# A change to a kernel

A Trainium2 kernel in Tile. Each change is traced through the code before it is run; then its result is given, and at the end why.

## The inputs

The reference program's inputs, by name, type and shape:

~~~text
L0_attn_x: float32 [4, 2048, 256]
L0_attn_in_proj_w: float32 [1024, 256]
L0_attn_conv_w: float32 [512, 1, 4]
L0_attn_conv_b: float32 [512]
L0_attn_x_proj_w: float32 [96, 512]
L0_attn_dt_proj_w: float32 [512, 64]
L0_attn_dt_proj_b: float32 [512]
L0_attn_A_log: float32 [512, 16]
L0_attn_out_proj_w: float32 [256, 512]
L0_ffn_Wg_DN: float32 [256, 8]
L0_ffn_Wl1_ND2H: float32 [8, 256, 1024]
L0_ffn_Wl2_NHD: float32 [8, 512, 256]
L0_c: float32 [4, 256]
L0_wmod: float32 [256, 1536]
~~~

## The kernel

This version passes the check below.

~~~python
from contextlib import ExitStack
import numpy as np
import concourse.bacc as bacc
import concourse.bass as bass
import concourse.tile as tile
from concourse import mybir
from concourse._compat import with_exitstack
from concourse.bass_utils import run_bass_kernel_spmd
F32 = mybir.dt.float32
I32 = mybir.dt.int32
AF = mybir.ActivationFunctionType
ALU = mybir.AluOpType
AX = mybir.AxisListType
P = 128
B, L, D = 4, 2048, 256
DI = 512
NS = 16
RK = 64
NE = 8
NR = NE - 1
H = 512
HC = H // P
T = 512
NT = T // P
NCH = L // T
KD = D // P
G = DI // P
NQ = 4
NJ = 4
EPS = 1e-5
@with_exitstack
def tile_block(ctx: ExitStack, tc: tile.TileContext, x, wi_t, conv_w, conv_b, xp_t, dt_t, a_log, wo_t,
               wg, w1, w2, c_t, wmod, out):
    nc = tc.nc
    mul, add, sub = ALU.mult, ALU.add, ALU.subtract
    NC = B * NCH
    groups = []
    for b in range(B):
        groups.append((b * NCH, NCH))
    GT = NCH * NT
    CAP = GT * P
    CAPP = CAP + P
    NTG = GT + NR - 1
    const = ctx.enter_context(tc.tile_pool(name="const", bufs=1))
    io = ctx.enter_context(tc.tile_pool(name="io", bufs=2))
    wk = ctx.enter_context(tc.tile_pool(name="wk", bufs=2))
    drm = ctx.enter_context(tc.tile_pool(name="drm", bufs=2, space=bass.MemoryType.DRAM))
    pmm = ctx.enter_context(tc.tile_pool(name="pmm", bufs=3, space=bass.MemoryType.PSUM))
    pda = ctx.enter_context(tc.tile_pool(name="pda", bufs=2, space=bass.MemoryType.PSUM))
    py = ctx.enter_context(tc.tile_pool(name="py", bufs=1, space=bass.MemoryType.PSUM))
    def mm_tile(name):
        return pmm.tile([P, 512], F32, tag="mm", name=name)
    ident = const.tile([P, P], F32, name="ident")
    nc.vector.memset(ident, 1.0)
    nc.gpsimd.affine_select(ident, ident, pattern=[[-1, P]], compare_op=ALU.is_equal, fill=0.0, base=0,
                            channel_multiplier=1)
    ones = const.tile([P, P], F32, name="ones")
    nc.vector.memset(ones, 1.0)
    tri = const.tile([P, P], F32, name="tri")
    nc.gpsimd.affine_select(tri, ones, pattern=[[1, P]], compare_op=ALU.is_gt, fill=0.0, base=0,
                            channel_multiplier=-1)
    ssum = const.tile([P, 32], F32, name="ssum")
    nc.vector.reduce_sum(ssum, ident.rearrange("p (n d) -> p d n", n=4), axis=AX.X)
    prio = const.tile([P, NR], F32, name="prio")
    ebase = const.tile([P, NR], F32, name="ebase")
    for i in range(NR):
        nc.vector.memset(prio[:, i : i + 1], float(NR - i))
        nc.vector.memset(ebase[:, i : i + 1], float(i * CAPP))
    tstep = const.tile([P, GT], F32, name="tstep")
    for i in range(GT):
        nc.vector.memset(tstep[:, i : i + 1], float(i * P))
    slot = const.tile([P, NTG], F32, name="slot")
    for i in range(NTG):
        nc.vector.memset(slot[:, i : i + 1], float(i))
    mhalf = const.tile([P, NT], F32, name="mhalf")
    nc.vector.memset(mhalf, -0.5)
    zero = const.tile([P, D], F32, name="zero")
    nc.vector.memset(zero, 0.0)
    a_sb = const.tile([P, G, NQ, NJ], F32, name="a_sb")
    nc.sync.dma_start(a_sb.rearrange("p g q j -> p (g q j)"), a_log)
    nc.scalar.activation(a_sb, a_sb, AF.Exp)
    nc.vector.tensor_scalar_mul(a_sb, a_sb, -1.0)
    cw = const.tile([P, G, 4], F32, name="cw")
    nc.sync.dma_start(cw, conv_w)
    cb = const.tile([P, G], F32, name="cb")
    nc.sync.dma_start(cb, conv_b)
    wi = const.tile([P, KD, 2 * DI], F32, name="wi")
    nc.sync.dma_start(wi, wi_t.rearrange("(k p) m -> p k m", p=P))
    xp = const.tile([P, G, 96], F32, name="xp")
    nc.sync.dma_start(xp, xp_t.rearrange("(g p) m -> p g m", p=P))
    nc.vector.tensor_scalar_mul(xp[:, :, 0:RK], xp[:, :, 0:RK], 0.5)
    nc.vector.tensor_scalar_mul(xp[:, :, RK : RK + NS], xp[:, :, RK : RK + NS], 0.25)
    nc.vector.tensor_scalar_mul(xp[:, :, RK + NS :], xp[:, :, RK + NS :], 0.5)
    dtw = const.tile([RK + 1, DI], F32, name="dtw")
    nc.sync.dma_start(dtw, dt_t)
    dts = const.tile([RK + 1, T], F32, name="dts")
    nc.vector.memset(dts[RK : RK + 1, :], 1.0)
    wgs = const.tile([P, KD, NE], F32, name="wgs")
    nc.sync.dma_start(wgs, wg.rearrange("(k p) n -> p k n", p=P))
    halo = const.tile([P, G, 3], F32, name="halo")
    hst = const.tile([P, G, NQ, NJ], F32, name="hst")
    wog = const.tile([P, G, D], F32, name="wog")
    cs = const.tile([P, KD, B], F32, name="cs")
    nc.sync.dma_start(cs, c_t.rearrange("(k p) b -> p k b", p=P))
    cth = const.tile([P, KD, B], F32, name="cth")
    nc.scalar.activation(cth, cs, AF.Tanh, scale=0.5)
    nc.vector.scalar_tensor_tensor(cth, cth, 1.0, cs, op0=add, op1=mul)
    nc.vector.tensor_scalar_mul(cth, cth, 0.5)
    modt = const.tile([P, 4, KD, B], F32, name="modt")
    gdr = drm.tile([2, B, D], F32, name="gdr", bufs=1)
    for mi, part in enumerate((0, 1, 3, 4)):
        wm = io.tile([P, 1024], F32, tag="xt", name=f"wm{part}").rearrange("p (k m) -> p k m", k=4)[:, 0:KD, :]
        nc.sync.dma_start(wm, wmod[:, part * D : (part + 1) * D].rearrange("(k p) m -> p k m", p=P))
        ps = mm_tile(f"psmod{part}")
        for h in range(KD):
            for k in range(KD):
                nc.tensor.matmul(ps[:, h * B : (h + 1) * B], wm[:, k, h * P : (h + 1) * P], cth[:, k, :],
                                 start=k == 0, stop=k == KD - 1)
        nc.vector.tensor_scalar_add(modt[:, mi].rearrange("p k b -> p (k b)"), ps[:, 0 : KD * B],
                                    1.0 if part in (1, 4) else 0.0)
    for gi, part in enumerate((2, 5)):
        wm = io.tile([P, 1024], F32, tag="xt", name=f"wm{part}").rearrange("p (k m) -> p k m", k=4)[:, 0:KD, :]
        nc.sync.dma_start(wm, wmod[:, part * D : (part + 1) * D].rearrange("(k p) m -> p k m", p=P))
        ps = mm_tile(f"psg{part}")[0:B, 0:D]
        for k in range(KD):
            nc.tensor.matmul(ps, cth[:, k, :], wm[:, k, :], start=k == 0, stop=k == KD - 1)
        gt = wk.tile([P, 512], F32, tag="th", name=f"gt{part}")[0:B, 0:D]
        nc.vector.tensor_scalar(gt, ps, 0.0, 2.0, op0=ALU.is_ge, op1=mul)
        gm = wk.tile([P, 512], F32, tag="q", name=f"gm{part}", bufs=3)[0:B, 0:D]
        nc.vector.tensor_copy(gm, ps)
        nc.vector.scalar_tensor_tensor(gm, gm, -1.0, gm, op0=mul, op1=ALU.max)
        nc.vector.tensor_scalar_max(gm, gm, 0.25)
        nc.vector.scalar_tensor_tensor(gm, gt, -1.0, gm, op0=add, op1=mul)
        nc.sync.dma_start(gdr[gi], gm)
    w1s = const.tile([P, KD, 2 * H], F32, name="w1s")
    w2s = const.tile([P, HC, D], F32, name="w2s")
    nc.sync.dma_start(w1s, w1[NR].rearrange("(k p) m -> p k m", p=P))
    nc.sync.dma_start(w2s, w2[NR].rearrange("(h p) d -> p h d", p=P))
    gb = {}
    def norm(xt, n, inplace):
        st6 = wk.tile([P, NT, 6], F32, tag="st6", name=f"st6{n}")
        mv = wk.tile([P, NT, 2], F32, tag="mv", name=f"mv{n}")
        rs = wk.tile([P, NT], F32, tag="rs", name=f"rs{n}")
        xh = xt if inplace else io.tile([P, NT, D], F32, tag="xt", name=f"xh{n}")
        for t in range(NT):
            nc.vector.bn_stats(st6[:, t, :], xt[:, t, :])
            nc.vector.bn_aggr(mv[:, t, :], st6[:, t, :])
        nc.vector.tensor_scalar_add(rs, mv[:, :, 1], EPS)
        nc.gpsimd.tensor_tensor(rs, rs, mhalf, op=ALU.pow)
        for t in range(NT):
            nc.vector.tensor_scalar(xh[:, t, :], xt[:, t, :], mv[:, t, 0:1], rs[:, t : t + 1], op0=sub, op1=mul)
        return xh
    def modulate(xh, which, b, n, tag):
        hf = wk.tile([P, KD, T], F32, tag=tag, name=f"hf{n}", bufs=1)
        for k in range(KD):
            pt = mm_tile(f"pt{n}_{k}")
            for t in range(NT):
                nc.tensor.transpose(pt[:, t * P : (t + 1) * P], xh[:, t, k * P : (k + 1) * P], ident)
            nc.scalar.activation(hf[:, k, :], pt, AF.Identity, scale=modt[:, which + 1, k, b : b + 1],
                                 bias=modt[:, which, k, b : b + 1])
        return hf
    def in_proj(ps, col, s):
        for k in range(KD):
            nc.tensor.matmul(ps, wi[:, k, col : col + P], s["h1"][:, k, :], start=k == 0, stop=k == KD - 1)
    def phase_a(c, s):
        b, ci = divmod(c, NCH)
        r0 = c * T
        def a_norm():
            if ci == 0:
                nc.vector.memset(halo, 0.0)
            xt = io.tile([P, NT, D], F32, tag="xt", name=f"xt{c}")
            nc.sync.dma_start(xt, x[r0 : r0 + T, :].rearrange("(t p) d -> p t d", p=P))
            s["h1"] = modulate(norm(xt, f"a{c}", True), 0, b, f"a{c}", "h1")
            s["u"] = wk.tile([P, G, T], F32, tag="u", name=f"u{c}", bufs=1)
            s["r2"] = wk.tile([P, G, T], F32, tag="r2", name=f"r2{c}", bufs=1)
        def a_conv(g):
            def f():
                ps = mm_tile(f"xs{c}_{g}")
                in_proj(ps, g * P, s)
                xs = wk.tile([P, T + 3], F32, tag="xs", name=f"xs_{c}_{g}", bufs=1)
                nc.gpsimd.tensor_copy(xs[:, 0:3], halo[:, g, :])
                nc.scalar.activation(xs[:, 3:], ps, AF.Copy)
                nc.gpsimd.tensor_copy(halo[:, g, :], xs[:, T:])
                xc = wk.tile([P, T], F32, tag="xc", name=f"xc{c}_{g}")
                nc.scalar.activation(xc, ps, AF.Identity, scale=cw[:, g, 3:4], bias=cb[:, g : g + 1])
                for k in (2, 1, 0):
                    nc.vector.scalar_tensor_tensor(xc, xs[:, k : k + T], cw[:, g, k : k + 1], xc, op0=mul, op1=add)
                th = wk.tile([P, T], F32, tag="tha", name=f"tha{c}_{g}", bufs=1)
                nc.scalar.activation(th, xc, AF.Tanh, scale=0.5)
                nc.vector.scalar_tensor_tensor(s["u"][:, g, :], th, 1.0, xc, op0=add, op1=mul)
            return f
        def a_res(g):
            def f():
                ps = mm_tile(f"res{c}_{g}")
                in_proj(ps, DI + g * P, s)
                th = wk.tile([P, T], F32, tag="tha", name=f"thr{c}_{g}", bufs=1)
                nc.scalar.activation(th, ps, AF.Tanh, scale=0.5)
                nc.vector.scalar_tensor_tensor(s["r2"][:, g, :], th, 1.0, ps, op0=add, op1=mul)
            return f
        def a_xproj():
            u = s["u"]
            ps = mm_tile(f"xp{c}")
            for g in range(G):
                nc.tensor.matmul(ps[0:96, :], xp[:, g, :], u[:, g, :], start=g == 0, stop=g == G - 1)
            nc.scalar.activation(dts[0:RK, :], ps[0:RK, :], AF.Copy)
            bc = wk.tile([P, T], F32, tag="xc", name=f"bc{c}")
            nc.scalar.activation(bc[RK:96, :], ps[RK:96, :], AF.Copy)
            bcd = drm.tile([2 * NS, T], F32, tag="bcd", name=f"bcd{c}")
            nc.sync.dma_start(bcd, bc[RK:96, :])
            for nm, o in (("br", 0), ("cr", NS)):
                t_ = wk.tile([P, NQ, T], F32, tag=nm, name=f"{nm}{c}", bufs=1)
                s[nm] = t_
                for n4 in range(4):
                    nc.sync.dma_start(
                        t_[n4 * 32 : (n4 + 1) * 32],
                        bcd[o : o + NS, :].rearrange("(q n) t -> n q t", n=4)[n4 : n4 + 1].to_broadcast([32, NQ, T]))
        def a_dt():
            u = s["u"]
            dd = drm.tile([DI, T], F32, tag="dd", name=f"dd{c}")
            du = drm.tile([DI, T], F32, tag="du", name=f"du{c}")
            dl = wk.tile([P, G, T], F32, tag="dl", name=f"dl{c}", bufs=1)
            ab = wk.tile([P, G, T], F32, tag="ab", name=f"ab{c}", bufs=1)
            for g in range(G):
                ps = mm_tile(f"dt{c}_{g}")
                nc.tensor.matmul(ps, dtw[:, g * P : (g + 1) * P], dts, start=True, stop=True)
                nc.scalar.activation(ab[:, g, :], ps, AF.Abs)
                nc.scalar.activation(dl[:, g, :], ps, AF.Relu)
            nc.scalar.activation(ab, ab, AF.Exp, scale=-1.0)
            nc.scalar.activation(ab, ab, AF.Ln, bias=1.0)
            nc.gpsimd.tensor_tensor(dl, dl, ab, op=add)
            nc.sync.dma_start(dd.rearrange("(g p) t -> p g t", p=P), dl)
            nc.gpsimd.tensor_tensor(u, dl, u, op=mul)
            nc.sync.dma_start(du.rearrange("(g p) t -> p g t", p=P), u)
            s["dd"], s["du"] = dd, du
        return ([(a_norm, 2)] + [(a_conv(g), 1) for g in range(G)] + [(a_xproj, 1), (a_dt, 2)]
                + [(a_res(g), 1) for g in range(G)])
    def phase_b(c, s):
        b, ci = divmod(c, NCH)
        def load(g, jp):
            for nm in ("dd", "du"):
                t_ = wk.tile([P, 2, T], F32, tag="r" + nm, name=f"r{nm}{c}_{g}_{jp}", bufs=3)
                r0 = g * P + jp * 64
                src = s[nm][r0 : r0 + 64, :].rearrange("(j d) t -> d j t", j=2)
                for n4 in range(4):
                    nc.sync.dma_start(t_[n4 * 32 : (n4 + 1) * 32], src)
                s["r" + nm, g, jp] = t_
        def unit(g, q):
            def f():
                if q == 0:
                    if g == 0:
                        s["yg"] = wk.tile([P, G, T], F32, tag="yg", name=f"yg{c}", bufs=1)
                        load(0, 0)
                        load(0, 1)
                    s["y"] = py.tile([P, T], F32, tag="y", name=f"y{c}_{g}")
                hts = []
                for jp in range(2):
                    rd, ru = s["rdd", g, jp], s["rdu", g, jp]
                    hs = wk.tile([P, 2, T], F32, tag="hs", name=f"hs{c}_{g}_{q}_{jp}", bufs=4)
                    nc.gpsimd.tensor_tensor(hs, ru, s["br"][:, q, None, :].to_broadcast([P, 2, T]), op=mul)
                    da = pda.tile([P, 2, T], F32, tag="da", name=f"da{c}_{g}_{q}_{jp}")
                    for jj in range(2):
                        j = jp * 2 + jj
                        nc.scalar.activation(da[:, jj, :], rd[:, jj, :], AF.Exp, scale=a_sb[:, g, q, j : j + 1])
                    for jj in range(2):
                        j = jp * 2 + jj
                        nc.vector.tensor_tensor_scan(da[:, jj, :], da[:, jj, :], hs[:, jj, :],
                                                     0.0 if ci == 0 else hst[:, g, q, j : j + 1], op0=mul, op1=add)
                    if ci + 1 < NCH:
                        nc.vector.tensor_copy(hst[:, g, q, jp * 2 : jp * 2 + 2], da[:, :, T - 1])
                    nc.vector.tensor_tensor(hs, da, s["cr"][:, q, None, :].to_broadcast([P, 2, T]), op=mul)
                    hts.append(hs)
                    if q == 3 and g + 1 < G:
                        load(g + 1, jp)
                for j in range(NJ):
                    nc.tensor.matmul(s["y"][32 * j : 32 * (j + 1), :], ssum, hts[j // 2][:, j % 2, :], start=q == 0,
                                     stop=q == NQ - 1, tile_position=(0, 32 * j))
            return f
        def gate(g):
            def f():
                nc.vector.tensor_tensor(s["yg"][:, g, :], s["y"], s["r2"][:, g, :], op=mul)
            return f
        st = []
        for g in range(G):
            st += [(unit(g, q), 1) for q in range(NQ)] + [(gate(g), 0.1)]
        return st
    def phase_c(c, s, gr):
        b, ci = divmod(c, NCH)
        gi = c - gr["c0"]
        def c_out():
            if ci == 0:
                ga = wk.tile([P, D], F32, tag="ga", name=f"ga{b}", bufs=1)
                nc.sync.dma_start(ga, gdr[0, b : b + 1, :].to_broadcast([P, D]))
                gb[b] = wk.tile([P, D], F32, tag="gb", name=f"gb{b}", bufs=2)
                nc.sync.dma_start(gb[b], gdr[1, b : b + 1, :].to_broadcast([P, D]))
                st = io.tile([P, G, D], F32, tag="xt", name=f"wo{c}")
                nc.sync.dma_start(st, wo_t.rearrange("(g p) d -> p g d", p=P))
                nc.gpsimd.tensor_tensor(st, st, ga[:, None, :].to_broadcast([P, G, D]), op=mul)
                nc.gpsimd.tensor_scalar(wog, st, 0.5, None, op0=mul)
            xr = io.tile([P, NT, D], F32, tag="xt", name=f"xr{c}")
            nc.sync.dma_start(xr, x[c * T : (c + 1) * T, :].rearrange("(t p) d -> p t d", p=P))
            for tp in range(NT // 2):
                ps = mm_tile(f"po{c}_{tp}").rearrange("p (t d) -> p t d", t=2)
                for t in range(2):
                    for g in range(G):
                        tt = tp * 2 + t
                        nc.tensor.matmul(ps[:, t, :], s["yg"][:, g, tt * P : (tt + 1) * P], wog[:, g, :],
                                         start=g == 0, stop=g == G - 1)
                nc.vector.tensor_tensor(xr[:, tp * 2 : tp * 2 + 2, :], ps, xr[:, tp * 2 : tp * 2 + 2, :], op=add)
            s["x1"] = xr
        def c_norm():
            xh = norm(s["x1"], f"c{c}", False)
            s["xh"] = xh
            s["h2"] = modulate(xh, 2, b, f"c{c}", "h2")
        def c_gate():
            if gi == 0:
                gr["sorted"] = drm.tile([NR * CAPP, D], F32, tag="srt", name=f"srt{c}")
                gr["ro"] = drm.tile([NTG * P, D], F32, tag="ro", name=f"ro{c}")
                gr["part"] = drm.tile([CAP, D], F32, tag="part", name=f"part{c}")
                gr["pos"] = wk.tile([P, GT], F32, tag="pos", name=f"pos{c}")
                gr["posi"] = wk.tile([P, GT], I32, tag="posi", name=f"posi{c}")
                gr["oh"] = wk.tile([P, GT, NR], F32, tag="oh", name=f"oh{c}")
                gr["g"] = wk.tile([P, GT], F32, tag="gw", name=f"gw{c}")
                gr["cnt"] = wk.tile([P, NR], F32, tag="cnt", name=f"cnt{c}")
                nc.vector.tensor_copy(gr["cnt"], ebase)
            ps = mm_tile(f"pg{c}")[:, 0 : NT * NE].rearrange("p (t n) -> p t n", t=NT)
            for t in range(NT):
                for k in range(KD):
                    nc.tensor.matmul(ps[:, t, :], s["h2"][:, k, t * P : (t + 1) * P], wgs[:, k, :], start=k == 0,
                                     stop=k == KD - 1)
            lg = ps[:, :, 0:NR]
            m = wk.tile([P, NT], F32, tag="m", name=f"m{c}", bufs=1)
            e = wk.tile([P, NT, NR], F32, tag="e", name=f"e{c}", bufs=1)
            v = gr["oh"][:, gi * NT : (gi + 1) * NT, :]
            gg = gr["g"][:, gi * NT : (gi + 1) * NT]
            bc = lambda t_: t_[:, :, None].to_broadcast([P, NT, NR])
            nc.vector.tensor_reduce(m, lg, axis=AX.X, op=ALU.max)
            nc.vector.tensor_tensor(e, lg, bc(m), op=sub)
            nc.scalar.activation(e, e, AF.Exp)
            nc.vector.tensor_reduce(m, e, axis=AX.X, op=ALU.max)
            nc.vector.tensor_tensor(v, e, bc(m), op=ALU.is_equal)
            nc.vector.tensor_tensor(v, v, prio[:, None, :].to_broadcast([P, NT, NR]), op=mul)
            nc.vector.tensor_reduce(m, v, axis=AX.X, op=ALU.max)
            nc.vector.tensor_tensor(v, v, bc(m), op=ALU.is_equal)
            nc.vector.tensor_tensor(e, e, v, op=mul)
            nc.vector.reduce_sum(m, e, axis=AX.X)
            nc.vector.reciprocal(gg, m)
            nc.vector.tensor_tensor(gg, gg, m, op=mul)
            pr = mm_tile(f"pr{c}")
            p4 = pr[:, 0 : NT * NR].rearrange("p (t n) -> p t n", t=NT)
            nc.tensor.matmul(p4, tri, v, start=True, stop=False)
            for j in range(NT - 1):
                nc.tensor.matmul(p4[:, j + 1 :, :], ones, v[:, j : j + 1, :].to_broadcast([P, NT - 1 - j, NR]),
                                 start=False, stop=j == NT - 2)
            tot = pr[:, NT * NR : (NT + 1) * NR]
            for j in range(NT):
                nc.tensor.matmul(tot, ones, v[:, j, :], start=j == 0, stop=j == NT - 1)
            nc.vector.tensor_tensor(e, p4, gr["cnt"][:, None, :].to_broadcast([P, NT, NR]), op=add)
            nc.vector.tensor_tensor(e, e, v, op=mul)
            nc.vector.reduce_sum(gr["pos"][:, gi * NT : (gi + 1) * NT], e, axis=AX.X)
            pos = gr["posi"][:, gi * NT : (gi + 1) * NT]
            nc.vector.tensor_copy(pos, gr["pos"][:, gi * NT : (gi + 1) * NT])
            nc.vector.tensor_tensor(gr["cnt"], tot, gr["cnt"], op=add)
            for t in range(NT):
                nc.gpsimd.indirect_dma_start(out=gr["sorted"], in_=s["xh"][:, t, :], in_offset=None,
                                             out_offset=bass.IndirectOffsetOnAxis(ap=pos[:, t : t + 1], axis=0))
        return [(c_out, 1), (c_norm, 1), (c_gate, 1)]
    def swiglu(xT, nt, wu, wd, n):
        f = HC // nt
        parts = []
        for pr in range(nt):
            zs = []
            for half in (1, 0):
                ps = mm_tile(f"z{n}_{pr}_{half}").rearrange("p (h t) -> p h t", h=f)
                for h in range(f):
                    col = half * H + (pr * f + h) * P
                    for k in range(KD):
                        nc.tensor.matmul(ps[:, h, :], wu[:, k, col : col + P], xT[:, k, :], start=k == 0,
                                         stop=k == KD - 1)
                zs.append(ps)
            zb, za = zs
            th = wk.tile([P, 512], F32, tag="th", name=f"th{n}_{pr}").rearrange("p (h t) -> p h t", h=f)
            nc.scalar.activation(th, zb, AF.Tanh, scale=0.5)
            q = wk.tile([P, 512], F32, tag="q", name=f"q{n}_{pr}", bufs=3).rearrange("p (h t) -> p h t", h=f)
            nc.vector.scalar_tensor_tensor(q, th, 1.0, zb, op0=add, op1=mul)
            nc.vector.scalar_tensor_tensor(q, q, 0.5, za, op0=mul, op1=mul)
            parts.append(q)
        po = mm_tile(f"po{n}").rearrange("p (t d) -> p t d", t=2)
        for t in range(nt):
            for hc in range(HC):
                q = parts[hc // f]
                nc.tensor.matmul(po[:, t, :], q[:, hc % f, t * P : (t + 1) * P], wd[:, hc, :], start=hc == 0,
                                 stop=hc == HC - 1)
        return po
    def phase_d(c, s, gr):
        b, ci = divmod(c, NCH)
        gi = c - gr["c0"]
        def half(hf):
            def f():
                po = swiglu(s["h2"][:, :, hf * 256 : hf * 256 + 256], 2, w1s, w2s, f"s{c}_{hf}")
                if hf == 0:
                    s["sh"] = wk.tile([P, NT, D], F32, tag="sh", name=f"sh{c}", bufs=1)
                sl = slice(hf * 2, hf * 2 + 2)
                nc.vector.tensor_tensor(s["sh"][:, sl, :], po, gb[b][:, None, :].to_broadcast([P, 2, D]), op=mul)
            return f
        def fin():
            nc.gpsimd.tensor_tensor(s["sh"], s["sh"], s["x1"], op=add)
            nc.sync.dma_start(gr["part"][gi * T : (gi + 1) * T, :].rearrange("(t p) d -> p t d", p=P), s["sh"])
            s.clear()
        return [(half(0), 1), (half(1), 1), (fin, 0.2)]
    def phase_e(gr):
        c0, n = gr["c0"], gr["n"]
        b = c0 // NCH
        ntg = n * NT + NR - 1
        def plan():
            cnt = gr["cnt"]
            crow = wk.tile([P, NR], I32, tag="crow", name=f"crow{c0}")
            nc.vector.tensor_copy(crow, cnt)
            for e in range(NR):
                r = nc.sync.value_load(crow[0:1, e : e + 1], min_val=e * CAPP, max_val=e * CAPP + CAP)
                nc.sync.dma_start(gr["sorted"][bass.ds(r, P), :], zero)
            ne = wk.tile([P, NR], F32, tag="ne", name=f"ne{c0}", bufs=1)
            nc.vector.tensor_tensor(ne, cnt, ebase, op=sub)
            cmp = wk.tile([P, NR, GT], F32, tag="cmp", name=f"cmp{c0}", bufs=1)
            nc.vector.tensor_tensor(cmp, ne[:, :, None].to_broadcast([P, NR, GT]),
                                    tstep[:, None, :].to_broadcast([P, NR, GT]), op=ALU.is_gt)
            nc.vector.reduce_sum(ne, cmp, axis=AX.X)
            ct = wk.tile([P, NR], F32, tag="ct", name=f"ct{c0}", bufs=1)
            nc.vector.tensor_copy(ct[:, 0:1], ne[:, 0:1])
            for e in range(1, NR):
                nc.vector.tensor_tensor(ct[:, e : e + 1], ct[:, e - 1 : e], ne[:, e : e + 1], op=add)
            off = wk.tile([P, NR], F32, tag="off", name=f"off{c0}", bufs=1)
            nc.vector.tensor_tensor(off, ct, ne, op=sub)
            nc.vector.scalar_tensor_tensor(off, off, float(P), ebase, op0=mul, op1=sub)
            go = wk.tile([P, GT, NR], F32, tag="go", name=f"go{c0}", bufs=1)
            nc.vector.tensor_tensor(go, gr["oh"], off[:, None, :].to_broadcast([P, GT, NR]), op=mul)
            gs = wk.tile([P, GT], F32, tag="gs", name=f"gs{c0}", bufs=1)
            nc.vector.reduce_sum(gs, go, axis=AX.X)
            nc.vector.tensor_tensor(gs, gs, gr["pos"], op=add)
            gr["gpos"] = wk.tile([P, GT], I32, tag="gpos", name=f"gpos{c0}")
            nc.vector.tensor_copy(gr["gpos"], gs)
            sl = wk.tile([P, NTG], F32, tag="sl", name=f"sl{c0}", bufs=1)
            nc.vector.tensor_scalar_add(ne[:, 0:1], ct[:, NR - 1 : NR], -1.0)
            nc.vector.tensor_scalar(sl, slot, ne[:, 0:1], None, op0=ALU.min)
            ge = wk.tile([P, NTG, NR], F32, tag="ge", name=f"ge{c0}", bufs=1)
            ctb = ct[:, None, :].to_broadcast([P, NTG, NR])
            nc.vector.tensor_tensor(ge, sl[:, :, None].to_broadcast([P, NTG, NR]), ctb, op=ALU.is_ge)
            ei = wk.tile([P, NTG], F32, tag="ei", name=f"ei{c0}", bufs=1)
            nc.vector.reduce_sum(ei, ge, axis=AX.X)
            nc.vector.tensor_tensor(ge, ge, ctb, op=mul)
            pv = wk.tile([P, NTG], F32, tag="pv", name=f"pv{c0}", bufs=1)
            nc.vector.tensor_reduce(pv, ge, axis=AX.X, op=ALU.max)
            nc.vector.tensor_tensor(pv, sl, pv, op=sub)
            nc.vector.tensor_scalar_mul(pv, pv, float(P))
            nc.vector.scalar_tensor_tensor(pv, ei, float(CAPP), pv, op0=mul, op1=add)
            gr["ei"] = wk.tile([P, NTG], I32, tag="eii", name=f"eii{c0}")
            gr["ri"] = wk.tile([P, NTG], I32, tag="rii", name=f"rii{c0}")
            nc.vector.tensor_copy(gr["ei"], ei)
            nc.vector.tensor_copy(gr["ri"], pv)
        def tile_(i):
            def f():
                nm = f"r{c0}_{i}"
                er = nc.sync.value_load(gr["ei"][0:1, i : i + 1], min_val=0, max_val=NR - 1)
                rr = nc.sync.value_load(gr["ri"][0:1, i : i + 1], min_val=0, max_val=NR * CAPP - P)
                wu = wk.tile([P, KD, 2 * H], F32, tag="wu", name=f"wu{nm}")
                wd = wk.tile([P, HC, D], F32, tag="wd", name=f"wd{nm}")
                nc.sync.dma_start(wu, w1[bass.ds(er, 1)].rearrange("e (k p) m -> p (e k) m", p=P))
                nc.sync.dma_start(wd, w2[bass.ds(er, 1)].rearrange("e (h p) d -> p (e h) d", p=P))
                xg = wk.tile([P, D], F32, tag="xg", name=f"xg{nm}")
                nc.sync.dma_start(xg, gr["sorted"][bass.ds(rr, P), :])
                pt = mm_tile(f"pt{nm}")[:, 0:256].rearrange("p (k t) -> p k t", k=KD)
                xT = wk.tile([P, KD, P], F32, tag="xT", name=f"xT{nm}")
                for k in range(KD):
                    nc.tensor.transpose(pt[:, k, :], xg[:, k * P : (k + 1) * P], ident)
                    nc.scalar.activation(xT[:, k, :], pt[:, k, :], AF.Identity, scale=modt[:, 3, k, b : b + 1],
                                         bias=modt[:, 2, k, b : b + 1])
                po = swiglu(xT, 1, wu, wd, nm)
                ro = wk.tile([P, D], F32, tag="ro", name=f"ro{nm}")
                nc.vector.tensor_tensor(ro, po[:, 0, :], gb[b], op=mul)
                nc.sync.dma_start(gr["ro"][i * P : (i + 1) * P, :], ro)
            return f
        return [(plan, 0.5)] + [(tile_(i), 1) for i in range(ntg)]
    def phase_f(gr):
        c0, n = gr["c0"], gr["n"]
        def comb(gi):
            def f():
                rt = io.tile([P, NT, D], F32, tag="xt", name=f"rt{c0}_{gi}")
                pa = wk.tile([P, NT, D], F32, tag="sh", name=f"pa{c0}_{gi}", bufs=1)
                nc.sync.dma_start(pa, gr["part"][gi * T : (gi + 1) * T, :].rearrange("(t p) d -> p t d", p=P))
                for t in range(NT):
                    tt = gi * NT + t
                    nc.gpsimd.indirect_dma_start(
                        out=rt[:, t, :], out_offset=None, in_=gr["ro"],
                        in_offset=bass.IndirectOffsetOnAxis(ap=gr["gpos"][:, tt : tt + 1], axis=0))
                for t in range(NT):
                    tt = gi * NT + t
                    nc.vector.scalar_tensor_tensor(rt[:, t, :], rt[:, t, :], gr["g"][:, tt : tt + 1], pa[:, t, :],
                                                   op0=mul, op1=add)
                r0 = (c0 + gi) * T
                nc.sync.dma_start(out[r0 : r0 + T, :].rearrange("(t p) d -> p t d", p=P), rt)
            return f
        return [(comb(gi), 1) for gi in range(n)]
    steps = []
    def put(st, t0, t1):
        tot = sum(w for _, w in st)
        done = 0.0
        for f, w in st:
            steps.append((t0 + (t1 - t0) * done / tot, len(steps), f))
            done += w
    for gi, (c0, n) in enumerate(groups):
        gr = dict(c0=c0, n=n)
        for c in range(c0, c0 + n):
            s = {}
            put(phase_a(c, s), c, c + 0.9)
            put(phase_b(c, s), c + 1, c + 2)
            put(phase_c(c, s, gr), c + 2, c + 2.3)
            put(phase_d(c, s, gr), c + 2.3, c + 3)
        ce = c0 + n
        span = groups[gi + 1][1] - 0.5 if gi + 1 < len(groups) else 1.0
        put(phase_e(gr), ce + 1.35, ce + 1.35 + span)
        put(phase_f(gr), ce + 1.4 + span, ce + 1.85 + span)
    for _, _, f in sorted(steps, key=lambda z: z[:2]):
        f()
NAMES = ("x", "wi_t", "conv_w", "conv_b", "xp_t", "dt_t", "a_log", "wo_t", "wg", "w1", "w2", "c_t", "wmod")
def kernel(L0_attn_x, L0_attn_in_proj_w, L0_attn_conv_w, L0_attn_conv_b, L0_attn_x_proj_w, L0_attn_dt_proj_w,
           L0_attn_dt_proj_b, L0_attn_A_log, L0_attn_out_proj_w, L0_ffn_Wg_DN, L0_ffn_Wl1_ND2H, L0_ffn_Wl2_NHD,
           L0_c, L0_wmod):
    n = np.asarray
    lay = (
        n(L0_attn_x).reshape(B * L, D),
        n(L0_attn_in_proj_w).T,
        n(L0_attn_conv_w).reshape(G, P, 4).transpose(1, 0, 2),
        n(L0_attn_conv_b).reshape(G, P).T,
        n(L0_attn_x_proj_w).T,
        np.concatenate([n(L0_attn_dt_proj_w).T, n(L0_attn_dt_proj_b)[None, :]], axis=0),
        n(L0_attn_A_log).reshape(G, NJ, 32, NQ, 4).transpose(4, 2, 0, 3, 1).reshape(P, G * NQ * NJ),
        n(L0_attn_out_proj_w).T,
        n(L0_ffn_Wg_DN),
        n(L0_ffn_Wl1_ND2H),
        n(L0_ffn_Wl2_NHD),
        n(L0_c).T,
        n(L0_wmod),
    )
    arrays = {f"in_{k}_dram": np.ascontiguousarray(v) for k, v in zip(NAMES, lay)}
    nc = bacc.Bacc("TRN2", target_bir_lowering=False, num_devices=1)
    aps = [nc.dram_tensor(k, v.shape, mybir.dt.from_np(v.dtype), kind="ExternalInput").ap() for k, v in arrays.items()]
    o = nc.dram_tensor("out_0_dram", (B * L, D), F32, kind="ExternalOutput").ap()
    with tile.TileContext(nc) as tc:
        tile_block(tc, *aps, o)
    r = run_bass_kernel_spmd(nc, [arrays], core_ids=[0])
    return r.results[0]["out_0_dram"].reshape(B, L, D)
~~~

## The check

Each version is built for the chip and then run in the instruction-level simulator with its race detector on. The run must end, and the outputs must be finite and agree with the reference within bounds. A version can fail by a data race, a semaphore race, a deadlock, NaN or inf, wrong values, a read of memory that it has not written, or a refusal by the build. The simulator fills memory that was never written with NaN and refuses most reads of bytes that still belong to an earlier tile. Tile gives a tile its slot at its first write; tiles of one tag take their slots in the order in which the code first writes them, while other ready work may be reordered; a deadlock over slots is found when the kernel is built. The race detector takes semaphore waits and drains, with what follows from them, as order. Queue order serves between TensorE's matmuls and transposes, except in the row-tile case below; on another engine it does not order a compute instruction's write after an earlier compute instruction's read, whatever the distance. It also counts as data races, when nothing orders them, two engines on one PSUM bank and 32-partition quadrant, reads included; two matmuls from different row tiles of one tiling mode into one bank and quadrant; and two Pool instructions in which different Q7 cores both read or both write the same 16 partitions, the cores being counted from each operand's start partition. A wait on an engine's compute instruction covers its earlier compute instructions. Most reads of SBUF or PSUM bytes last written under another tensor's name are refused, padding included.

## Change 1, to the kernel above

~~~diff
--- before.py
+++ after.py
@@ -1,4 +1,4 @@
-from contextlib import ExitStack
+from contextlib import ExitStack, nullcontext
 import numpy as np
 import concourse.bacc as bacc
 import concourse.bass as bass
@@ -28,25 +28,28 @@
 NQ = 4
 NJ = 4
 EPS = 1e-5
+MMB = 4
 @with_exitstack
 def tile_block(ctx: ExitStack, tc: tile.TileContext, x, wi_t, conv_w, conv_b, xp_t, dt_t, a_log, wo_t,
                wg, w1, w2, c_t, wmod, out):
     nc = tc.nc
     mul, add, sub = ALU.mult, ALU.add, ALU.subtract
-    NC = B * NCH
+    after = mybir.DependencyInfo(mybir.DependencyClass.NoSync, mybir.DependencyReason.SCHED_ONLY)
     groups = []
     for b in range(B):
-        groups.append((b * NCH, NCH))
+        parts = (NCH - 1, 1) if b == B - 1 else (NCH,)
+        for i, n in enumerate(parts):
+            groups.append((b * NCH + sum(parts[:i]), n))
     GT = NCH * NT
     CAP = GT * P
     CAPP = CAP + P
     NTG = GT + NR - 1
     const = ctx.enter_context(tc.tile_pool(name="const", bufs=1))
-    io = ctx.enter_context(tc.tile_pool(name="io", bufs=2))
+    io = ctx.enter_context(tc.tile_pool(name="io", bufs=4))
     wk = ctx.enter_context(tc.tile_pool(name="wk", bufs=2))
     drm = ctx.enter_context(tc.tile_pool(name="drm", bufs=2, space=bass.MemoryType.DRAM))
-    pmm = ctx.enter_context(tc.tile_pool(name="pmm", bufs=3, space=bass.MemoryType.PSUM))
-    pda = ctx.enter_context(tc.tile_pool(name="pda", bufs=2, space=bass.MemoryType.PSUM))
+    pmm = ctx.enter_context(tc.tile_pool(name="pmm", bufs=MMB, space=bass.MemoryType.PSUM))
+    pda = ctx.enter_context(tc.tile_pool(name="pda", bufs=7 - MMB, space=bass.MemoryType.PSUM))
     py = ctx.enter_context(tc.tile_pool(name="py", bufs=1, space=bass.MemoryType.PSUM))
     def mm_tile(name):
         return pmm.tile([P, 512], F32, tag="mm", name=name)
@@ -135,7 +138,6 @@
     w1s = const.tile([P, KD, 2 * H], F32, name="w1s")
     w2s = const.tile([P, HC, D], F32, name="w2s")
     nc.sync.dma_start(w1s, w1[NR].rearrange("(k p) m -> p k m", p=P))
-    nc.sync.dma_start(w2s, w2[NR].rearrange("(h p) d -> p h d", p=P))
     gb = {}
     def norm(xt, n, inplace):
         st6 = wk.tile([P, NT, 6], F32, tag="st6", name=f"st6{n}")
@@ -147,8 +149,10 @@
             nc.vector.bn_aggr(mv[:, t, :], st6[:, t, :])
         nc.vector.tensor_scalar_add(rs, mv[:, :, 1], EPS)
         nc.gpsimd.tensor_tensor(rs, rs, mhalf, op=ALU.pow)
+        nb = wk.tile([P, NT], F32, tag="nb", name=f"nb{n}")
+        nc.vector.scalar_tensor_tensor(nb, mv[:, :, 0], -1.0, rs, op0=mul, op1=mul)
         for t in range(NT):
-            nc.vector.tensor_scalar(xh[:, t, :], xt[:, t, :], mv[:, t, 0:1], rs[:, t : t + 1], op0=sub, op1=mul)
+            nc.scalar.activation(xh[:, t, :], xt[:, t, :], AF.Identity, scale=rs[:, t : t + 1], bias=nb[:, t : t + 1])
         return xh
     def modulate(xh, which, b, n, tag):
         hf = wk.tile([P, KD, T], F32, tag=tag, name=f"hf{n}", bufs=1)
@@ -172,7 +176,7 @@
             nc.sync.dma_start(xt, x[r0 : r0 + T, :].rearrange("(t p) d -> p t d", p=P))
             s["h1"] = modulate(norm(xt, f"a{c}", True), 0, b, f"a{c}", "h1")
             s["u"] = wk.tile([P, G, T], F32, tag="u", name=f"u{c}", bufs=1)
-            s["r2"] = wk.tile([P, G, T], F32, tag="r2", name=f"r2{c}", bufs=1)
+            s["r2"] = wk.tile([P, G, T], F32, tag="r2", name=f"r2{c}", bufs=2)
         def a_conv(g):
             def f():
                 ps = mm_tile(f"xs{c}_{g}")
@@ -207,30 +211,34 @@
             nc.scalar.activation(bc[RK:96, :], ps[RK:96, :], AF.Copy)
             bcd = drm.tile([2 * NS, T], F32, tag="bcd", name=f"bcd{c}")
             nc.sync.dma_start(bcd, bc[RK:96, :])
-            for nm, o in (("br", 0), ("cr", NS)):
-                t_ = wk.tile([P, NQ, T], F32, tag=nm, name=f"{nm}{c}", bufs=1)
-                s[nm] = t_
-                for n4 in range(4):
-                    nc.sync.dma_start(
-                        t_[n4 * 32 : (n4 + 1) * 32],
-                        bcd[o : o + NS, :].rearrange("(q n) t -> n q t", n=4)[n4 : n4 + 1].to_broadcast([32, NQ, T]))
+            for q in range(NQ):
+                for nm, o in (("br", 0), ("cr", NS)):
+                    t_ = wk.tile([P, T], F32, tag=f"{nm}{q}", name=f"{nm}{c}_{q}", bufs=1)
+                    s[nm, q] = t_
+                    for n4 in range(4):
+                        r = o + q * 4 + n4
+                        nc.sync.dma_start(t_[n4 * 32 : (n4 + 1) * 32], bcd[r : r + 1, :].to_broadcast([32, T]))
         def a_dt():
             u = s["u"]
             dd = drm.tile([DI, T], F32, tag="dd", name=f"dd{c}")
             du = drm.tile([DI, T], F32, tag="du", name=f"du{c}")
-            dl = wk.tile([P, G, T], F32, tag="dl", name=f"dl{c}", bufs=1)
-            ab = wk.tile([P, G, T], F32, tag="ab", name=f"ab{c}", bufs=1)
-            for g in range(G):
-                ps = mm_tile(f"dt{c}_{g}")
-                nc.tensor.matmul(ps, dtw[:, g * P : (g + 1) * P], dts, start=True, stop=True)
-                nc.scalar.activation(ab[:, g, :], ps, AF.Abs)
-                nc.scalar.activation(dl[:, g, :], ps, AF.Relu)
-            nc.scalar.activation(ab, ab, AF.Exp, scale=-1.0)
-            nc.scalar.activation(ab, ab, AF.Ln, bias=1.0)
-            nc.gpsimd.tensor_tensor(dl, dl, ab, op=add)
-            nc.sync.dma_start(dd.rearrange("(g p) t -> p g t", p=P), dl)
-            nc.gpsimd.tensor_tensor(u, dl, u, op=mul)
-            nc.sync.dma_start(du.rearrange("(g p) t -> p g t", p=P), u)
+            for gp in range(2):
+                dl = wk.tile([P, 2, T], F32, tag="dl", name=f"dl{c}_{gp}", bufs=1)
+                ab = wk.tile([P, 2, T], F32, tag="ab", name=f"ab{c}_{gp}", bufs=1)
+                for g2 in range(2):
+                    g = gp * 2 + g2
+                    ps = mm_tile(f"dt{c}_{g}")
+                    nc.tensor.matmul(ps, dtw[:, g * P : (g + 1) * P], dts, start=True, stop=True)
+                    nc.scalar.activation(ab[:, g2, :], ps, AF.Abs)
+                    nc.scalar.activation(dl[:, g2, :], ps, AF.Relu)
+                nc.scalar.activation(ab, ab, AF.Exp, scale=-1.0)
+                nc.scalar.activation(ab, ab, AF.Ln, bias=1.0)
+                nc.gpsimd.tensor_tensor(dl, dl, ab, op=add)
+                rows = slice(gp * 2 * P, (gp + 1) * 2 * P)
+                nc.sync.dma_start(dd[rows, :].rearrange("(g p) t -> p g t", p=P), dl)
+                ug = u[:, gp * 2 : gp * 2 + 2, :]
+                nc.gpsimd.tensor_tensor(ug, dl, ug, op=mul)
+                nc.sync.dma_start(du[rows, :].rearrange("(g p) t -> p g t", p=P), ug)
             s["dd"], s["du"] = dd, du
         return ([(a_norm, 2)] + [(a_conv(g), 1) for g in range(G)] + [(a_xproj, 1), (a_dt, 2)]
                 + [(a_res(g), 1) for g in range(G)])
@@ -248,7 +256,6 @@
             def f():
                 if q == 0:
                     if g == 0:
-                        s["yg"] = wk.tile([P, G, T], F32, tag="yg", name=f"yg{c}", bufs=1)
                         load(0, 0)
                         load(0, 1)
                     s["y"] = py.tile([P, T], F32, tag="y", name=f"y{c}_{g}")
@@ -256,28 +263,30 @@
                 for jp in range(2):
                     rd, ru = s["rdd", g, jp], s["rdu", g, jp]
                     hs = wk.tile([P, 2, T], F32, tag="hs", name=f"hs{c}_{g}_{q}_{jp}", bufs=4)
-                    nc.gpsimd.tensor_tensor(hs, ru, s["br"][:, q, None, :].to_broadcast([P, 2, T]), op=mul)
-                    da = pda.tile([P, 2, T], F32, tag="da", name=f"da{c}_{g}_{q}_{jp}")
+                    nc.gpsimd.tensor_tensor(hs, ru, s["br", q][:, None, :].to_broadcast([P, 2, T]), op=mul)
                     for jj in range(2):
                         j = jp * 2 + jj
-                        nc.scalar.activation(da[:, jj, :], rd[:, jj, :], AF.Exp, scale=a_sb[:, g, q, j : j + 1])
-                    for jj in range(2):
-                        j = jp * 2 + jj
-                        nc.vector.tensor_tensor_scan(da[:, jj, :], da[:, jj, :], hs[:, jj, :],
+                        da = pda.tile([P, T], F32, tag="da", name=f"da{c}_{g}_{q}_{j}")
+                        nc.scalar.activation(da, rd[:, jj, :], AF.Exp, scale=a_sb[:, g, q, j : j + 1])
+                        nc.vector.tensor_tensor_scan(da, da, hs[:, jj, :],
                                                      0.0 if ci == 0 else hst[:, g, q, j : j + 1], op0=mul, op1=add)
-                    if ci + 1 < NCH:
-                        nc.vector.tensor_copy(hst[:, g, q, jp * 2 : jp * 2 + 2], da[:, :, T - 1])
-                    nc.vector.tensor_tensor(hs, da, s["cr"][:, q, None, :].to_broadcast([P, 2, T]), op=mul)
+                        if ci + 1 < NCH:
+                            nc.scalar.activation(hst[:, g, q, j : j + 1], da[:, T - 1 : T], AF.Copy)
+                        nc.vector.tensor_tensor(hs[:, jj, :], da, s["cr", q], op=mul)
                     hts.append(hs)
                     if q == 3 and g + 1 < G:
                         load(g + 1, jp)
-                for j in range(NJ):
-                    nc.tensor.matmul(s["y"][32 * j : 32 * (j + 1), :], ssum, hts[j // 2][:, j % 2, :], start=q == 0,
-                                     stop=q == NQ - 1, tile_position=(0, 32 * j))
+                last = None
+                for j in (2, 3, 0, 1):
+                    m = nc.tensor.matmul(s["y"][32 * j : 32 * (j + 1), :], ssum, hts[j // 2][:, j % 2, :],
+                                         start=q == 0, stop=q == NQ - 1, tile_position=(0, 32 * j))
+                    if last is not None:
+                        tc.add_manual_dep(m.ins, last.ins.name, after, reason="column groups side by side")
+                    last = m
             return f
         def gate(g):
             def f():
-                nc.vector.tensor_tensor(s["yg"][:, g, :], s["y"], s["r2"][:, g, :], op=mul)
+                nc.vector.tensor_tensor(s["r2"][:, g, :], s["y"], s["r2"][:, g, :], op=mul)
             return f
         st = []
         for g in range(G):
@@ -296,6 +305,9 @@
                 nc.sync.dma_start(st, wo_t.rearrange("(g p) d -> p g d", p=P))
                 nc.gpsimd.tensor_tensor(st, st, ga[:, None, :].to_broadcast([P, G, D]), op=mul)
                 nc.gpsimd.tensor_scalar(wog, st, 0.5, None, op0=mul)
+                st = io.tile([P, HC, D], F32, tag="xt", name=f"w2s{c}")
+                nc.sync.dma_start(st, w2[NR].rearrange("(h p) d -> p h d", p=P))
+                nc.gpsimd.tensor_tensor(w2s, st, gb[b][:, None, :].to_broadcast([P, HC, D]), op=mul)
             xr = io.tile([P, NT, D], F32, tag="xt", name=f"xr{c}")
             nc.sync.dma_start(xr, x[c * T : (c + 1) * T, :].rearrange("(t p) d -> p t d", p=P))
             for tp in range(NT // 2):
@@ -303,7 +315,7 @@
                 for t in range(2):
                     for g in range(G):
                         tt = tp * 2 + t
-                        nc.tensor.matmul(ps[:, t, :], s["yg"][:, g, tt * P : (tt + 1) * P], wog[:, g, :],
+                        nc.tensor.matmul(ps[:, t, :], s["r2"][:, g, tt * P : (tt + 1) * P], wog[:, g, :],
                                          start=g == 0, stop=g == G - 1)
                 nc.vector.tensor_tensor(xr[:, tp * 2 : tp * 2 + 2, :], ps, xr[:, tp * 2 : tp * 2 + 2, :], op=add)
             s["x1"] = xr
@@ -314,7 +326,7 @@
         def c_gate():
             if gi == 0:
                 gr["sorted"] = drm.tile([NR * CAPP, D], F32, tag="srt", name=f"srt{c}")
-                gr["ro"] = drm.tile([NTG * P, D], F32, tag="ro", name=f"ro{c}")
+                gr["ro"] = drm.tile([(gr["n"] * NT + NR - 1) * P, D], F32, tag="ro", name=f"ro{c}")
                 gr["part"] = drm.tile([CAP, D], F32, tag="part", name=f"part{c}")
                 gr["pos"] = wk.tile([P, GT], F32, tag="pos", name=f"pos{c}")
                 gr["posi"] = wk.tile([P, GT], I32, tag="posi", name=f"posi{c}")
@@ -364,18 +376,22 @@
                 nc.gpsimd.indirect_dma_start(out=gr["sorted"], in_=s["xh"][:, t, :], in_offset=None,
                                              out_offset=bass.IndirectOffsetOnAxis(ap=pos[:, t : t + 1], axis=0))
         return [(c_out, 1), (c_norm, 1), (c_gate, 1)]
-    def swiglu(xT, nt, wu, wd, n):
+    def swiglu_up(xT, nt, wu, n):
         f = HC // nt
         parts = []
         for pr in range(nt):
             zs = []
+            last = None
             for half in (1, 0):
                 ps = mm_tile(f"z{n}_{pr}_{half}").rearrange("p (h t) -> p h t", h=f)
                 for h in range(f):
                     col = half * H + (pr * f + h) * P
                     for k in range(KD):
-                        nc.tensor.matmul(ps[:, h, :], wu[:, k, col : col + P], xT[:, k, :], start=k == 0,
-                                         stop=k == KD - 1)
+                        m = nc.tensor.matmul(ps[:, h, :], wu[:, k, col : col + P], xT[:, k, :], start=k == 0,
+                                             stop=k == KD - 1)
+                        if last is not None:
+                            tc.add_manual_dep(m.ins, last.ins.name, after, reason="gate half first")
+                        last = m
                 zs.append(ps)
             zb, za = zs
             th = wk.tile([P, 512], F32, tag="th", name=f"th{n}_{pr}").rearrange("p (h t) -> p h t", h=f)
@@ -384,6 +400,9 @@
             nc.vector.scalar_tensor_tensor(q, th, 1.0, zb, op0=add, op1=mul)
             nc.vector.scalar_tensor_tensor(q, q, 0.5, za, op0=mul, op1=mul)
             parts.append(q)
+        return parts
+    def swiglu_down(parts, nt, wd, n):
+        f = HC // nt
         po = mm_tile(f"po{n}").rearrange("p (t d) -> p t d", t=2)
         for t in range(nt):
             for hc in range(HC):
@@ -396,14 +415,14 @@
         gi = c - gr["c0"]
         def half(hf):
             def f():
-                po = swiglu(s["h2"][:, :, hf * 256 : hf * 256 + 256], 2, w1s, w2s, f"s{c}_{hf}")
+                n = f"s{c}_{hf}"
+                po = swiglu_down(swiglu_up(s["h2"][:, :, hf * 256 : hf * 256 + 256], 2, w1s, n), 2, w2s, n)
                 if hf == 0:
                     s["sh"] = wk.tile([P, NT, D], F32, tag="sh", name=f"sh{c}", bufs=1)
                 sl = slice(hf * 2, hf * 2 + 2)
-                nc.vector.tensor_tensor(s["sh"][:, sl, :], po, gb[b][:, None, :].to_broadcast([P, 2, D]), op=mul)
+                nc.vector.tensor_tensor(s["sh"][:, sl, :], po, s["x1"][:, sl, :], op=add)
             return f
         def fin():
-            nc.gpsimd.tensor_tensor(s["sh"], s["sh"], s["x1"], op=add)
             nc.sync.dma_start(gr["part"][gi * T : (gi + 1) * T, :].rearrange("(t p) d -> p t d", p=P), s["sh"])
             s.clear()
         return [(half(0), 1), (half(1), 1), (fin, 0.2)]
@@ -431,13 +450,14 @@
             off = wk.tile([P, NR], F32, tag="off", name=f"off{c0}", bufs=1)
             nc.vector.tensor_tensor(off, ct, ne, op=sub)
             nc.vector.scalar_tensor_tensor(off, off, float(P), ebase, op0=mul, op1=sub)
-            go = wk.tile([P, GT, NR], F32, tag="go", name=f"go{c0}", bufs=1)
-            nc.vector.tensor_tensor(go, gr["oh"], off[:, None, :].to_broadcast([P, GT, NR]), op=mul)
-            gs = wk.tile([P, GT], F32, tag="gs", name=f"gs{c0}", bufs=1)
+            nt = n * NT
+            go = wk.tile([P, GT, NR], F32, tag="go", name=f"go{c0}", bufs=1)[:, 0:nt, :]
+            nc.vector.tensor_tensor(go, gr["oh"][:, 0:nt, :], off[:, None, :].to_broadcast([P, nt, NR]), op=mul)
+            gs = wk.tile([P, GT], F32, tag="gs", name=f"gs{c0}", bufs=1)[:, 0:nt]
             nc.vector.reduce_sum(gs, go, axis=AX.X)
-            nc.vector.tensor_tensor(gs, gs, gr["pos"], op=add)
+            nc.vector.tensor_tensor(gs, gs, gr["pos"][:, 0:nt], op=add)
             gr["gpos"] = wk.tile([P, GT], I32, tag="gpos", name=f"gpos{c0}")
-            nc.vector.tensor_copy(gr["gpos"], gs)
+            nc.vector.tensor_copy(gr["gpos"][:, 0:nt], gs)
             sl = wk.tile([P, NTG], F32, tag="sl", name=f"sl{c0}", bufs=1)
             nc.vector.tensor_scalar_add(ne[:, 0:1], ct[:, NR - 1 : NR], -1.0)
             nc.vector.tensor_scalar(sl, slot, ne[:, 0:1], None, op0=ALU.min)
@@ -456,29 +476,52 @@
             gr["ri"] = wk.tile([P, NTG], I32, tag="rii", name=f"rii{c0}")
             nc.vector.tensor_copy(gr["ei"], ei)
             nc.vector.tensor_copy(gr["ri"], pv)
-        def tile_(i):
-            def f():
-                nm = f"r{c0}_{i}"
+        def load(i):
+            nm = f"r{c0}_{i}"
+            with tc.issue_after(gr["last"]) if "last" in gr else nullcontext():
                 er = nc.sync.value_load(gr["ei"][0:1, i : i + 1], min_val=0, max_val=NR - 1)
                 rr = nc.sync.value_load(gr["ri"][0:1, i : i + 1], min_val=0, max_val=NR * CAPP - P)
-                wu = wk.tile([P, KD, 2 * H], F32, tag="wu", name=f"wu{nm}")
-                wd = wk.tile([P, HC, D], F32, tag="wd", name=f"wd{nm}")
-                nc.sync.dma_start(wu, w1[bass.ds(er, 1)].rearrange("e (k p) m -> p (e k) m", p=P))
-                nc.sync.dma_start(wd, w2[bass.ds(er, 1)].rearrange("e (h p) d -> p (e h) d", p=P))
-                xg = wk.tile([P, D], F32, tag="xg", name=f"xg{nm}")
-                nc.sync.dma_start(xg, gr["sorted"][bass.ds(rr, P), :])
-                pt = mm_tile(f"pt{nm}")[:, 0:256].rearrange("p (k t) -> p k t", k=KD)
-                xT = wk.tile([P, KD, P], F32, tag="xT", name=f"xT{nm}")
-                for k in range(KD):
-                    nc.tensor.transpose(pt[:, k, :], xg[:, k * P : (k + 1) * P], ident)
-                    nc.scalar.activation(xT[:, k, :], pt[:, k, :], AF.Identity, scale=modt[:, 3, k, b : b + 1],
-                                         bias=modt[:, 2, k, b : b + 1])
-                po = swiglu(xT, 1, wu, wd, nm)
+            xg = wk.tile([P, D], F32, tag="xg", name=f"xg{nm}")
+            nc.sync.dma_start(xg, gr["sorted"][bass.ds(rr, P), :])
+            wu = wk.tile([P, KD, 2 * H], F32, tag="wu", name=f"wu{nm}")
+            nc.sync.dma_start(wu, w1[bass.ds(er, 1)].rearrange("e (k p) m -> p (e k) m", p=P))
+            wd = wk.tile([P, HC, D], F32, tag="wd", name=f"wd{nm}")
+            gr["last"] = nc.sync.dma_start(wd, w2[bass.ds(er, 1)].rearrange("e (h p) d -> p (e h) d", p=P)).ins
+            gr["w", i] = wu, wd, xg
+        def turn(i):
+            nm = f"r{c0}_{i}"
+            xg = gr["w", i][2]
+            pt = mm_tile(f"pt{nm}")[:, 0:256].rearrange("p (k t) -> p k t", k=KD)
+            xT = wk.tile([P, KD, P], F32, tag="xT", name=f"xT{nm}")
+            for k in range(KD):
+                nc.tensor.transpose(pt[:, k, :], xg[:, k * P : (k + 1) * P], ident)
+                nc.scalar.activation(xT[:, k, :], pt[:, k, :], AF.Identity, scale=modt[:, 3, k, b : b + 1],
+                                     bias=modt[:, 2, k, b : b + 1])
+            gr["xT", i] = xT
+        def first():
+            load(0)
+            turn(0)
+        def up(i):
+            def f():
+                if i + 1 < ntg:
+                    load(i + 1)
+                gr["q", i] = swiglu_up(gr["xT", i], 1, gr["w", i][0], f"r{c0}_{i}")
+                if i + 1 < ntg:
+                    turn(i + 1)
+            return f
+        def down(i):
+            def f():
+                nm = f"r{c0}_{i}"
+                po = swiglu_down(gr["q", i], 1, gr["w", i][1], nm)
                 ro = wk.tile([P, D], F32, tag="ro", name=f"ro{nm}")
                 nc.vector.tensor_tensor(ro, po[:, 0, :], gb[b], op=mul)
                 nc.sync.dma_start(gr["ro"][i * P : (i + 1) * P, :], ro)
-            return f
-        return [(plan, 0.5)] + [(tile_(i), 1) for i in range(ntg)]
+                del gr["w", i], gr["xT", i], gr["q", i]
+            return f
+        st = [(plan, 0.5), (first, 0.5)]
+        for i in range(ntg):
+            st += [(up(i), 1), (down(i), 0.5)]
+        return st
     def phase_f(gr):
         c0, n = gr["c0"], gr["n"]
         def comb(gi):
@@ -510,14 +553,14 @@
         gr = dict(c0=c0, n=n)
         for c in range(c0, c0 + n):
             s = {}
-            put(phase_a(c, s), c, c + 0.9)
+            put(phase_a(c, s), c - 0.35, c + 0.5)
             put(phase_b(c, s), c + 1, c + 2)
             put(phase_c(c, s, gr), c + 2, c + 2.3)
             put(phase_d(c, s, gr), c + 2.3, c + 3)
         ce = c0 + n
         span = groups[gi + 1][1] - 0.5 if gi + 1 < len(groups) else 1.0
-        put(phase_e(gr), ce + 1.35, ce + 1.35 + span)
-        put(phase_f(gr), ce + 1.4 + span, ce + 1.85 + span)
+        put(phase_e(gr), ce + 1.7, ce + 1.7 + span)
+        put(phase_f(gr), ce + 1.8 + span, ce + 1.85 + span)
     for _, _, f in sorted(steps, key=lambda z: z[:2]):
         f()
 NAMES = ("x", "wi_t", "conv_w", "conv_b", "xp_t", "dt_t", "a_log", "wo_t", "wg", "w1", "w2", "c_t", "wmod")
@@ -544,7 +587,7 @@
     nc = bacc.Bacc("TRN2", target_bir_lowering=False, num_devices=1)
     aps = [nc.dram_tensor(k, v.shape, mybir.dt.from_np(v.dtype), kind="ExternalInput").ap() for k, v in arrays.items()]
     o = nc.dram_tensor("out_0_dram", (B * L, D), F32, kind="ExternalOutput").ap()
-    with tile.TileContext(nc) as tc:
+    with tile.TileContext(nc, schedule_with_timeline_sim=True) as tc:
         tile_block(tc, *aps, o)
     r = run_bass_kernel_spmd(nc, [arrays], core_ids=[0])
     return r.results[0]["out_0_dram"].reshape(B, L, D)
~~~

### Trace

1. The diff in order.
- `groups`: batch 3 splits into (12,3) and (15,1).
- Pools: `io` 2→4, `pmm` 3→4, `pda` 2→3.
- `w2s` is now written in `c_out` at `ci == 0`, scaled by `gb[b]`.
- `norm`: tag `nb`, ScalarE apply.
- `r2` bufs 2; `yg` removed, `gate` writes `r2` in place.
- `br`/`cr` become eight tags of [P,T], bufs 1.
- `dl`/`ab` become [P,2,T], two trips.
- `da` becomes [P,T]; the `hst` copy moves to ScalarE; `y` matmul order (2,3,0,1) with manual edges.
- DRAM `ro` sized per group; `swiglu` split; `plan` sliced to `nt`; phase e pipelined.
- Times: phase a at c−0.35..c+0.5, e at ce+1.7, f at ce+1.8+span; `schedule_with_timeline_sim=True`.

2. PSUM: 4 + 3 + 1 = 8 banks. ScalarE reads `da[:, T - 1 : T]` while VectorE reads `da` for the `cr` product. Tile serializes two engines on one bank within a tensor, which closes that pair. The `y` matmuls all sit on row tile 0, and each `start=q == 0` clears only its own quadrant.

3. SBUF change in KiB: `io` +8, `r2` +8, `yg` −8, `dl` −4, `ab` −4, `br`/`cr` 0. Only `nb` remains: 16 bytes padded, two slots. The pools fit as before within that small growth.

4. Phase a times. Weights total 2+4+1+2+4 = 13, so one unit is 0.85/13 = 0.0654. `a_norm` runs at c−0.35; `a_conv` at c−0.219..c−0.023; `a_xproj` at c−0.35+6·0.0654 = c+0.042; `a_dt` at c+0.108; `a_res` at c+0.238..c+0.435.

5. Phase b(c−1) spans c..c+1 with weight 16.4. `unit(g,q)` reads `s["br", q]` and `s["cr", q]` of chunk c−1; g=3 runs at c+0.75..c+0.93. So `br0(c)`, traced at c+0.042 with bufs 1, must wait for `unit(3,0)` of chunk c−1, traced at c+0.75. Does something that unit needs stand behind the `br0(c)` write?

6. What `unit(3,0)` of c−1 needs: `rdd`/`rdu` from `load(3, jp)` (c+0.68, reading `dd(c−1)`, `drm` bufs 2), `hs`, `da`, `y`. None of these tags has a first write that depends on `br(c)`. The `br(c)` DMA is held until its slot is free, and other ready work on the sync queue may pass it. In the passing version `a_xproj` ran at c+0.415 with one `br` slot, also ahead of the g=3 reads, so the inversion is not new, but the argument rests on the needs listed here. First readers of `br(c)` are at c+1. No cycle arises here.

7. `h1` (bufs 1): `h1(c)` is written at c−0.35; the last readers of `h1(c−1)` are `a_res` at c−0.565, earlier in trace. `u` (bufs 1): written from c−0.219, `u(c−1)` is freed by the `du` DMA at c−0.89. Both are in order.

8. `r2` (bufs 2): `r2(c)` is first written at c+0.238. `r2(c−2)` is last read by `c_out(c−2)` at time c. `r2(c−1)` holds the other slot. The slot is free in trace order. `gate(g)` reads `r2[:, g]` written by `a_res(g)` under the same name.

9. `dd`/`du`: `dd(c)` is written at c+0.108, after `dd(c−2)` is last loaded at c−0.32. `dl` trip 1 waits on trip 0's DMA and multiply, all traced earlier. Rows 0:256 and 256:512 cover `DI`. Broadcast row: the old `(q n)` split gave row o + 4q + n4, equal to `r`.

10. `w2s`: written at `c_out(c)`, time c+2, for c = 0,4,8,12. Readers in `phase_d(c−1)` run at c+1.3..c+1.94, before it in trace; `phase_d(c)` at c+2.3 follows. Scaling columns d of `w2` by `gb[b]` equals scaling `po`, and `x1` is added from the same rows `sl`. Chunk 15 has ci=3 and uses the batch-3 copy. The Pool write reads and writes the same partitions 0..127.

11. Group tiles (bufs 2). Group (8,4): ce=12, span 3−0.5 = 2.5, e at 13.7..16.2, f at 16.3..16.35. Group (12,3): `c_gate(12)` at 14.2, ce=15, span 0.5, e at 16.7..17.2, f at 17.3. Group (15,1): `c_gate(15)` at 17.2 takes the slots of group (8,4), whose `g` is released by 16.35. It fits. For full groups, (0,4) ends f at 4+1.85+3.5 = 9.35, before `c_gate(8)` at 10.2.

12. Is `plan` traced after the group's last gate? `c_gate(ce−1)` is at ce+1.2, `plan` at ce+1.7; `fin(ce−1)` at ce+1.3+0.7·2/2.2 = ce+1.94. `comb(n−1)` for (12,3): f at 17.3.., `fin(14)` at 16.94. For (15,1): f at 18.8, `fin(15)` at 17.94. `part` is written first.

13. `gb` (bufs 2): `gb[b]` is last read by `down` up to ce+1.7+3.5 = 9.2 for b=0; `gb[2]` is written at 10. For b=1 the end is 13.2 and `gb[3]` comes at 14. Clear.

14. Tag `sh` (bufs 1), shared by `sh(c)` and `pa`. `sh(c)` lives c+2.3..c+2.94. Group (0,4): `comb` at 9.3, 9.3125.. . `half(0)` of chunk 7 is at 9.3 too; is the tie or the overlap harmful? `sh7` and `pa0_0` are traced at about 9.3: ce+1.8+span = 4+1.8+3.5 = 9.3, and 7+2.3 = 9.3. Whichever wins the tie, `pa0_1..3` at 9.3125..9.3375 are traced after `half(0)` writes `sh7` and before `half(1)` at 9.618 and `fin` at 9.94. So `pa0_1` waits for `fin(7)`, which needs `half(1)` of chunk 7.

15. Does `half(1)` of chunk 7 depend on the waiting `comb`? It needs `mm`, `th`, `q` slots, `h2(7)` and `x1(7)`. `comb` writes `rt` (tag `xt`) and `pa`, no PSUM. In the passing version f began at ce+1.4+span = 8.9 and ran to 9.35, with `comb` at 8.9, 9.01, 9.125, 9.24, so three of them lay outside the `sh` window. Now the `rt` tiles matter: tag `xt`, 4 slots. Trace order: `xr7` (9.0, held until `half(1)` at 9.618), `xh7` (9.1, freed by `c_gate` 9.2), `rt0..rt3`, then `xt10` at 9.65. `xr7` plus `rt1`, `rt2`, `rt3` fill at most four slots; `rt0` goes first or waits in the same set. `half(1)` writes no `xt` tile. Its `mm` tiles at 9.618 precede `pt` of `a_norm(10)` at 9.65. Earlier `mm` tiles come from phase a (to 9.435), c, d and e, none waiting on `pa0_1..3`. So `half(1)` and `fin(7)` run, `sh` is released, the `pa` loads follow, `rt` slots drain. The chain resolves if the scheduler lets ready work pass held instructions, as stated.

16. Short groups. `oh`, `pos`, `g`, `gpos` are read only on `0:nt`. Group (15,1): nt=4, ntg=10, `ro` has 1280 rows. Tiles needed are at most nt+6, slots beyond clamp by `ALU.min` to the last tile, and `down(i)` writes every `ro` row for i<ntg. `sorted` padding is zeroed from `crow` as before.

17. Phase e pipeline. `wu`, `wd`, `xg`, `xT` have 2 slots: `load(i+1)` needs `wd(i−1)`, freed by `down(i−1)`, traced earlier. Tag `q` has 3 slots: `q(i)` is held between `up(i)` and `down(i)`, and `half` takes two more: 3. `mm`: `swiglu_up` holds 2 of 4. The manual edges point only to earlier-traced instructions, and `issue_after` chains loads in index order.

18. Weighing. No certain fault was found. The riskiest new access is `pa` queued behind `sh(c)` on one slot together with four `rt` tiles; `bufs=4` on `io` and the absence of any `xt` write in `half(1)` close it. A build-time slot deadlock or a tight SBUF total remains the residual risk. The forecast is a pass.

Verdict before the run: it passes the check (chance of passing: 57 in 100).

### Result

The version passed the check.

## Why change 1 passed

A near version read memory that it had not written, or went out of bounds:

~~~text
RuntimeError: Attempt to read data for sbuf tensor oh12_14878 (id: 1890) accessed memory that's potentially conflicting with
  - oh4_5070 (line 334, id: 682)
~~~

From that version to this one (the hunks that bear on the fault; 10 others are left out):

~~~diff
--- before.py
+++ after.py
@@ -444,11 +451,12 @@
             nc.vector.tensor_tensor(off, ct, ne, op=sub)
             nc.vector.scalar_tensor_tensor(off, off, float(P), ebase, op0=mul, op1=sub)
-            go = wk.tile([P, GT, NR], F32, tag="go", name=f"go{c0}", bufs=1)
-            nc.vector.tensor_tensor(go, gr["oh"], off[:, None, :].to_broadcast([P, GT, NR]), op=mul)
-            gs = wk.tile([P, GT], F32, tag="gs", name=f"gs{c0}", bufs=1)
+            nt = n * NT
+            go = wk.tile([P, GT, NR], F32, tag="go", name=f"go{c0}", bufs=1)[:, 0:nt, :]
+            nc.vector.tensor_tensor(go, gr["oh"][:, 0:nt, :], off[:, None, :].to_broadcast([P, nt, NR]), op=mul)
+            gs = wk.tile([P, GT], F32, tag="gs", name=f"gs{c0}", bufs=1)[:, 0:nt]
             nc.vector.reduce_sum(gs, go, axis=AX.X)
-            nc.vector.tensor_tensor(gs, gs, gr["pos"], op=add)
+            nc.vector.tensor_tensor(gs, gs, gr["pos"][:, 0:nt], op=add)
             gr["gpos"] = wk.tile([P, GT], I32, tag="gpos", name=f"gpos{c0}")
-            nc.vector.tensor_copy(gr["gpos"], gs)
+            nc.vector.tensor_copy(gr["gpos"][:, 0:nt], gs)
             sl = wk.tile([P, NTG], F32, tag="sl", name=f"sl{c0}", bufs=1)
             nc.vector.tensor_scalar_add(ne[:, 0:1], ct[:, NR - 1 : NR], -1.0)
~~~

The risk lies in the short groups that `parts = (NCH - 1, 1)` creates. `gr["oh"]` stays `[P, GT, NR]` with GT = 16, but `c_gate` writes only `gr["oh"][:, gi * NT : (gi + 1) * NT, :]`. That is columns 0:12 for group (12,3) and 0:4 for (15,1). The tag has two slots: `oh4` leaves its slot after its `plan`, and `oh12` takes it.

The near version's `plan` read the whole tile in `tensor_tensor(go, gr["oh"], ...)`. Columns 12:16 of `oh12` still held bytes of `oh4`, the pair the message names. The deciding rule is the check's: most reads of SBUF or PSUM bytes last written under another tensor's name are refused.

This version sets `nt = n * NT` and reads `gr["oh"][:, 0:nt, :]` and `gr["pos"][:, 0:nt]`, and it writes `gr["gpos"][:, 0:nt]`. `comb` reads only columns `tt` below `nt`. The unsliced `pos` read would likely have been refused next (not run).

The original kernel had the whole-tile reads too. There every group had n = NCH, so all 16 columns were written. On a chip the stale columns would likely feed only unread `gpos` columns (not run).

The trace in hindsight. Step 16 decided it: "`oh`, `pos`, `g`, `gpos` are read only on `0:nt`" holds in `plan` and `comb`. Step 18 ranked the `pa`/`sh` slot first, but the near version failed on the short-group read.

Step 10 gives a loose range in "Readers in `phase_d(c−1)` run at c+1.3..c+1.94". `w2s` is read by `half(0)` at c+1.3 and `half(1)` at c+1.62; `fin` at c+1.94 does not read it. The order against `c_out` at c+2 still holds.

Step 15 closed on a condition about the scheduler. The pass settles the doubts of steps 15 and 18 for this build: no slot deadlock on `sh`, `xt` or `br`, and SBUF fits.

To carry over. When a change lets a group fill only part of a tile still sized for the full group, as with `oh` and `pos` here, list the columns written and check every read of that tile against them. A whole-tile read of a tile that is only partly written in a reused slot meets the earlier tile's bytes, and the check refuses most such reads.
